# A change to a kernel

A Trainium2 kernel in raw Bass. Each change is traced through the code before it is run; then its result is given, and at the end why.

## The inputs

The reference program's inputs, by name, type and shape:

~~~text
x: float32 [32, 128, 128]
ctx_768: float32 [32, 128, 96]
mask_BxS2_bk0: bool [32, 128]
L0_attn_Wq: float32 [128, 128]
L0_attn_bq: float32 [128]
L0_attn_Wk: float32 [128, 128]
L0_attn_bk: float32 [128]
L0_attn_Wv: float32 [128, 128]
L0_attn_bv: float32 [128]
L0_attn_Wo: float32 [128, 128]
L0_attn_bo: float32 [128]
L0_xattn_Wq: float32 [128, 128]
L0_xattn_bq: float32 [128]
L0_xattn_Wk: float32 [96, 128]
L0_xattn_bk: float32 [128]
L0_xattn_Wv: float32 [96, 128]
L0_xattn_bv: float32 [128]
L0_xattn_Wo: float32 [128, 128]
L0_xattn_bo: float32 [128]
L0_ffn_router_w: float32 [128, 8]
L0_ffn_router_b: float32 [8]
L0_ffn_routed_w1: float32 [8, 128, 64]
L0_ffn_routed_w3: float32 [8, 128, 64]
L0_ffn_routed_w2: float32 [8, 64, 128]
L0_ffn_shared_w1: float32 [2, 128, 64]
L0_ffn_shared_w3: float32 [2, 128, 64]
L0_ffn_shared_w2: float32 [2, 64, 128]
L1_attn_W_attn: float32 [128, 384]
L1_attn_b_attn: float32 [384]
L1_attn_W_proj: float32 [128, 128]
L1_attn_b_proj: float32 [128]
L1_xattn_ln_x_g: float32 [96]
L1_xattn_ln_x_b: float32 [96]
L1_xattn_ln_l_g: float32 [128]
L1_xattn_ln_l_b: float32 [128]
L1_xattn_qn_g: float32 [64]
L1_xattn_kn_g: float32 [64]
L1_xattn_Wq: float32 [128, 128]
L1_xattn_Wkv: float32 [256, 96]
L1_xattn_Wlkv: float32 [256, 128]
L1_xattn_Wo: float32 [128, 128]
L1_xattn_bo: float32 [128]
L1_ffn_router_w: float32 [128, 8]
L1_ffn_router_b: float32 [8]
L1_ffn_w1: float32 [8, 128, 512]
L1_ffn_b1: float32 [8, 512]
L1_ffn_w2: float32 [8, 512, 128]
L1_ffn_b2: float32 [8, 128]
~~~

## The kernel

This version passes the check below. Parts that the changes do not touch are left out, as marked.

~~~python
from contextlib import ExitStack
import math
import numpy as np
import concourse.bass as bass
from concourse import mybir
F32, F32R, U8, I32 = mybir.dt.float32, mybir.dt.float32r, mybir.dt.uint8, mybir.dt.int32
ACT, ALU, AX = mybir.ActivationFunctionType, mybir.AluOpType, mybir.AxisListType
P = 128
B, D, DC = 32, 128, 96
H, DH = 16, 8
GB = 4
NG = B // GB
GT = GB * P
# ... lines 14 to 25 left out
ROW = P + 2
BLANKS = 4
NOWHERE = 1 << 20
AW = ["q", "q2", "k", "k2", "v", "o"]
ATT = {"self": 0, "cross": 1, "causal": 2}
N_WEIGHTS = 3 * len(AW) * P
COL_LATENT = 3 * 4
COL_V0 = COL_LATENT + 6
COL_RELU = COL_V0 + 1
# ... lines 35 to 42 left out
C_ID, C_ONES, C_MASK = 0, P, 5 * P
# ... lines 44 to 62 left out
def phase_semaphores(nc, ctx, phase, kind):
    numbers = sorted(nc.free_semaphores)[-2 * PHASE_SEMS:]
    own, other = (numbers[i * PHASE_SEMS:(i + 1) * PHASE_SEMS] for i in (phase % 2, 1 - phase % 2))
    free = iter(own)
    def sem(name):
        return ctx.enter_context(nc.semaphore(f"{kind}_{name}", num=next(free)))
    return sem, range(other[0], other[-1] + 1)
def batch_columns(tile, it, n):
    return tile[:, bass.ds(it * (8 * P) + n * P, P)]
def load_setup(nc, x, weights, cols, rows, consts, later, sb, sem, ready, routed):
    with ExitStack() as ctx:
        staged = ctx.enter_context(nc.sbuf_tensor("staged_consts", [P, N_CONST_R], F32))
        staged_w = ctx.enter_context(nc.sbuf_tensor("staged_weights", [P, N_WEIGHTS], F32))
        block = ctx.enter_context(nc.Block())
# ... lines 77 to 80 left out
        def _(sp):
            def load_group(sp, G, done):
                sp.dma_start(sb["x"][:, G * GT:(G + 1) * GT].rearrange("p (b d) -> p b d", d=D),
                             x[G * GB:(G + 1) * GB].rearrange("b p d -> p b d")).then_inc(done, 16)
            sp.dma_start(staged[:, :], consts[:, 0:N_CONST_R]).then_inc(consts_in, 16)
            load_group(sp, 0, x_in)
            sp.dma_start(staged_w[:, :], weights).then_inc(weights_in, 16)
            load_group(sp, 1, x_in)
            for G in range(2, NG):
                load_group(sp, G, ready["x"])
            for name, tile, src in later:
                sp.dma_start(sb[tile][:, :], src).then_inc(ready[name], 16)
            sp.wait_ge(blank_made, 2)
            sp.dma_start(routed.rearrange("(p n r) c -> p n (r c)", p=P, r=BLANKS),
                         sb["blank"][:, :, :].rearrange("p r c -> p (r c)").unsqueeze(1)
                         .broadcast_to([P, N_ROUTED // (P * BLANKS), BLANKS * ROW])).then_inc(ready["blank"], 16)
            sp.wait_ge(x_in, 32)
        @block.gpsimd
        def _(pool):
            pool.memset(sb["head_ones"][:, :, :], 0.0).then_inc(ones_zero, 1)
            pool.memset(sb["blank"][:, :, :], 0.0).then_inc(blank_made, 1)
            pool.wait_ge(blank_made, 1)
            pool.memset(sb["blank"][:, :, P].bitcast(I32), NOWHERE).then_inc(blank_made, 1)
            for m in sb["maxes"]:
                pool.memset(m[:, :], 0.0)
            for v in sb["v"]:
                pool.memset(v[:, :, :, :], 0.0)
            pool.wait_ge(ones_zero, 1)
            for j in range(U):
                pool.memset(sb["head_ones"][:, j, DH * j:DH * (j + 1)], 1.0)
        @block.scalar
        def _(act):
            act.dma_start(sb["const"][:, :], consts[:, N_CONST_R:N_CONST]).then_inc(rows_in, 16)
            act.dma_start(sb["cols"][:, :], cols).then_inc(rows_in, 16)
            act.dma_start(sb["rows"][:, :], rows).then_inc(rows_in, 16)
            w_out = weights.rearrange("p (a n c) -> p a n c", n=len(AW), c=P)[:, :, AW.index("o"), :]
            act.dma_start(sb["w_out"][:, :].rearrange("p (a c) -> p a c", c=P), w_out).then_inc(rows_in, 16)
            act.wait_ge(consts_in, 16)
            act.activation(sb["const_r"][:, :], staged[:, :], ACT.Copy)
            act.activation(sb["ident"][:, :], staged[:, C_ID:C_ID + P], ACT.Copy)
        @block.vector
        def _(dve):
# ... lines 123 to 126 left out
            for name in "qk":
# ... lines 128 to 130 left out
                bias, partner_bias = sb["cols"][:, c:c + 1], sb["cols"][:, c + 1:c + 2]
                dve.tensor_tensor(w, w, table(C_TURN, P), ALU.mult).then_inc(turned, 1)
                dve.tensor_tensor(partner, partner, table(C_TURN + P, P), ALU.mult).then_inc(turned, 1)
                dve.tensor_tensor(bias, bias, table(C_TURN_COL, 1), ALU.mult).then_inc(turned, 1)
# ... lines 135 to 138 left out
                dve.tensor_tensor(bias, bias, partner_bias, ALU.add).then_inc(turned, 1)
                made += 2
            dve.wait_ge(turned, made)
            dve.tensor_copy(sb["w_hi"][:, :], staged_w[:, :]).then_inc(split, 1)
            dve.tensor_copy(sb["rows_hi"][:, :], sb["rows"][:, 0:N_ROWS_R]).then_inc(split, 1)
            dve.wait_ge(split, 2)
            dve.tensor_tensor(sb["w_lo"][:, :], staged_w[:, :], sb["w_hi"][:, :].bitcast(F32), ALU.subtract)
            dve.tensor_tensor(sb["rows_lo"][:, :], sb["rows"][:, 0:N_ROWS_R], sb["rows_hi"][:, :].bitcast(F32), ALU.subtract)
ORDERS = {
    "self": {
        "PE": "T s0 f0 m y f1 q^5 s1 k^6 x^7 w k2^6 q2^5 v^4",
        "ACT": "ln^7 m e0 qh^3 xh^7 kh^5 e1",
        "DVE": "m0 a q^5 mo^10 k^6 m1 xl^7 n v^4 k2^6 q2^5",
# ... lines 152 to 160 stand in the diff
        "PE": "s0 k^5 T m y f0 s1 x^6 f1 w q^5 v^4",
        "ACT": "m kh^5 e0 xh^6 e1 k^6 q^5 ln^7 qh^4",
        "DVE": "m0 mo^8 a m1 xl^6 n v^4",
        "POOL": "rs^7 kl^3 q1 q0 km ql^2 bo^4",
    },
    "latent": {
        "PE": "K+2 C^8 T+0 m+0 w-1 f+0 y-2 X^9 s+1 P+5 o-1",
        "ACT": "v+3 sq+3 ax^8 e-1 ac^7 ln^10 oc-2 cp+4 kh+2",
        "DVE": "mc^12 ss+3 M+0 mx^14 d+2 hc^7 hx^8 sp+0 u+3 kl+2 n-1 a-2",
# ... lines 170 to 176 stand in the diff
    def kind(n):
        return kinds[n // B]
    def of_group(G):
        return kinds[G // NG]
    def weight(G, name, rows=P):
        c = (ATT[of_group(G)] * len(AW) + AW.index(name)) * P
        return sb["w_hi"][0:rows, c:c + P], sb["w_lo"][0:rows, c:c + P]
    def bias(G, name):
        c = ATT[of_group(G)] * 4 + AW.index(name)
        return sb["cols"][:, c:c + 1]
    def rows(G, at):
        c = at + ATT[of_group(G)] * P
        return sb["rows"][:, c:c + P]
# ... lines 190 to 196 left out
    def x_group(G, tile="x"):
        return sb[tile][:, G % NG * GT:(G % NG + 1) * GT]
    S, T = bank[:, 0:2 * GT], bank[:, 2 * GT:6 * GT]
    OM, PB = bank[:, 6 * GT:7 * GT], bank[:, 7 * GT:8 * GT]
    def s_bank(u):
        return S[:, (u % 2) * GT:(u % 2 + 1) * GT].rearrange("p (j k) -> p j k", j=U)
    def t_bank(u):
        return T[:, u * GT:(u + 1) * GT]
    AHEAD = {"T": 0, "f0": 0, "f1": 0, "y": -2, "s0": 2, "s1": 2, "m": 1, "w": -1, "e0": 0, "e1": 0, "x0": 0, "x1": 0,
             "m0": 2, "m1": 2, "n": -1, "a": -2, "mc": 1, "q0": 1, "q1": 1, "km2": 2, "km": 3}
    def steps(engine):
        for n in range(-10, NBT + 2):
# ... lines 209 to 219 stand in the diff
        number = {}
        for name, i in steps(engine):
            if name in names:
# ... lines 223 to 229 stand in the diff
    with ExitStack() as ctx:
        def buf(name, shape, dt=F32):
            return ctx.enter_context(nc.sbuf_tensor(f"{kinds[0]}_{name}", shape, dt))
        sem, used_before = phase_semaphores(nc, ctx, phase, kinds[0])
        stats, mean_var = buf("stats", [P, GB, 6]), buf("mean_var", [P, GB, 2])
        var_eps, rstd, power = buf("var_eps", [P, GB]), buf("rstd", [P, GB]), buf("power", [P, GB])
        shift_ln = buf("shift_ln", [P, GB])
        xn = buf("xn", [P, GB, D])
        x_hi, x_lo = buf("x_hi", [P, GT], F32R), buf("x_lo", [P, GT], F32R)
# ... lines 239 to 244 stand in the diff
        full = [buf(f"full{i}", [P, GT]) for i in range(2)]
        kq_hi = [[buf(f"kq_hi{i}{j}", [P, GT], F32R) for j in range(2)] for i in range(2)]
        kq_lo = [[buf(f"kq_lo{i}{j}", [P, GT], F32R) for j in range(2)] for i in range(2)]
# ... lines 248 to 260 left out
        pb_read = sem("pb_read")
        max_done, clipped = sem("max_done"), sem("clipped")
        recip_done, heads_done, x_kept = sem("recip_done"), sem("heads_done"), sem("x_kept")
        power_done, var_done, rstd_made, rstd_done = (sem("power_done"), sem("var_done"), sem("rstd_made"),
                                                      sem("rstd_done"))
# ... lines 266 to 271 stand in the diff
        def rows_of(u):
            return slice(32 * u, 32 * u + 32)
        def batch_cols(n):
            return slice((n % GB) * P, (n % GB + 1) * P)
        def parts_of(G):
            return max(rounded["kh", G], rounded["qh", G]), max(remainders["kl", G], remainders["ql", G])
        @block.tensor
        def _(pe):
            def split_matmul(out, l, r):
                pe.matmul(out, l[0], r[0], start=True, stop=False)
                pe.matmul(out, l[0], r[1], start=False, stop=False)
                return pe.matmul(out, l[1], r[0], start=False, stop=True)
# ... lines 284 to 293 left out
            def scores(n, pair):
                causal = kind(n) == "causal"
# ... lines 296 to 306 left out
            def key_scores(n):
                causal, clip = kind(n) == "causal", kind(n) == "cross"
# ... lines 309 to 349 left out
            def weigh(n):
# ... lines 351 to 353 left out
                pe.wait_ge(neg_max_done, min(n + 3, NBT))
                pe.wait_ge(pb_read, pb_uses["v", n // GB])
# ... lines 356 to 362 left out
            def bank_free(name, i):
                if pb_uses[name, i] > 1:
                    pe.wait_ge(pb_read, pb_uses[name, i] - 1)
# ... lines 366 to 383 left out
            def project(name, G):
                from_context = of_group(G) == "cross" and name != "q"
                bank_free(name, G)
                hi, lo = (c_hi, c_lo) if from_context else (x_hi, x_lo)
                w = weight(G, name, DC if from_context else P)
                if name == "v":
                    for b in range(GB):
                        cols = slice(b * P, (b + 1) * P)
                        mm = split_matmul(PB[:, cols], (hi[:, cols], lo[:, cols]), w)
# ... lines 393 to 400 stand in the diff
                elif step == "y":
                    out_project(i)
                elif step in ("s0", "s1"):
# ... lines 404 to 415 left out
        def _(act):
            def exps(n, pair):
# ... lines 418 to 420 left out
                act.activation(probs[n % 2][:, 2 * pair:2 * pair + 2, :, :].rearrange("p u j q -> p (u j q)"),
                               T[:, 2 * pair * GT:(2 * pair + 2) * GT], ACT.Exp, scale=scale).then_inc(exp_done, 1)
            def copy_neg_max(n):
# ... lines 424 to 426 left out
                act.activation(neg_max[n % 2][:, :], OM, ACT.Copy).then_inc(neg_max_done, 1)
            def full_free(engine, G, i):
                if G > 0:
                    engine.wait_ge(hi_done, rounded[("kh", "qh")[i], G - 1])
                    engine.wait_ge(lo_done, remainders[("kl", "ql")[i], G - 1])
            def evict(name, G):
# ... lines 433 to 435 left out
                act.activation(full[i][:, :], PB, ACT.Identity, bias=bias(G, name)).then_inc(pb_read, 1)
            def hi_of(G, i):
# ... lines 438 to 441 left out
                else:
                    act.wait_ge(pb_read, pb_uses["kq"[i], G])
                act.activation(kq_hi[i][G % 2][:, :], full[i][:, :], ACT.Copy).then_inc(hi_done, 1)
            def layernorm(G):
# ... lines 446 to 448 left out
                for b in range(GB):
                    op = act.activation(xn[:, b, :], x_of(GB * G + b), ACT.Identity,
                                        scale=rstd[:, b:b + 1], bias=shift_ln[:, b:b + 1])
                op.then_inc(xn_done, 1)
            def round_inputs(G):
                act.wait_ge(x_transposed, G + 1)
                act.activation(x_hi[:, :], PB, ACT.Copy).then_inc(x_hi_done, 1)
# ... lines 456 to 463 stand in the diff
                elif step in ("k", "q"):
                    evict(step, i)
                elif step in ("kh", "qh"):
                    hi_of(i, "kq".index(step[0]))
                elif step == "xh":
                    round_inputs(i)
                elif step == "ch":
# ... lines 471 to 474 left out
        def _(dve):
            def head_max(n, pair):
# ... lines 477 to 480 left out
                dve.tensor_reduce(out.rearrange("p j u -> p u j"), S.rearrange("p (u j k) -> p u j k", u=2, j=U),
                                  AX.X, ALU.max, negate=True).then_inc(max_done, 1)
            def clip_scores(n, pair):
                dve.wait_ge(keyed, 2 * (n - B0) + pair + 1)
                t = T[:, 2 * pair * GT:(2 * pair + 2) * GT]
                dve.tensor_scalar(t, t, CLAMP / scale, -CLAMP / scale, ALU.min, ALU.max).then_inc(clipped, 1)
# ... lines 487 to 493 left out
            def rotate(name, G):
# ... lines 495 to 499 left out
                dve.scalar_tensor_tensor(dst[:, :, :], PB.rearrange("p (b t) -> p b t", t=P), bias(G, name),
                                         (sin if second else cos).unsqueeze(1).broadcast_to([P, GB, P]),
                                         ALU.add, ALU.mult).then_inc(pb_read, 1)
            def values(G):
# ... lines 504 to 511 left out
                op.then_inc(pb_read, 1)
            def moments(G):
                if of_group(G) == "self" and G >= 2:
                    dve.wait_ge(x_ready, 16 * (NG - 2))
                if G >= NG:
                    dve.wait_ge(pb_read, pb_uses["y", GB * (G - NG) + GB - 1])
# ... lines 518 to 526 left out
            def input_lo(G):
                dve.wait_ge(x_hi_done, G + 1)
                dve.tensor_tensor(x_lo[:, :], PB, x_hi[:, :].bitcast(F32), ALU.subtract).then_inc(pb_read, 1)
# ... lines 530 to 536 stand in the diff
                dve.wait_ge(lo_done, remainders[("kl", "ql")[i], G])
                c = 2 * (G % NG) + i
                dve.tensor_reduce(sb["lo_sums"][:, c:c + 1], kq_lo[i][G % 2][:, :].bitcast(F32),
                                  AX.X, ALU.add).then_inc(lo_summed, 1)
            def add_output(n):
# ... lines 542 to 549 stand in the diff
                elif step == "n":
                    normalise(i)
                elif step == "a":
# ... lines 553 to 568 left out
        def _(pool):
# ... lines 570 to 582 left out
            def add_bias(G):
                pool.wait_ge(xn_done, G + 1)
                if of_group(G) == "cross":
                    pool.wait_ge(x_kept, 16 * (G - G0 + 1))
                x = x_group(G)
                pool.tensor_tensor(x, x, rows(G, 0).unsqueeze(1).broadcast_to([P, GB, P]), ALU.add).then_inc(biased, 1)
            def turned(G, i):
                last = max(pb_uses["kq"[i], G], pb_uses[("k2", "q2")[i], G])
                pool.wait_ge(pb_read, last)
                if G > 0:
                    pool.wait_ge(hi_done, rounded[("kh", "qh")[i], G - 1])
# ... lines 594 to 596 left out
            def lo_of(G, i):
                pool.wait_ge(hi_done, rounded[("kh", "qh")[i], G])
                if G > 1:
                    pool.wait_ge(shifted, 2 * (GB * G - GB))
                    if of_group(G - 2) == "cross":
                        pool.wait_ge(lo_summed, sums[("ks", "qs")[i], G - 2])
                pool.tensor_tensor(kq_lo[i][G % 2][:, :], full[i][:, :], kq_hi[i][G % 2][:, :].bitcast(F32),
                                   ALU.subtract).then_inc(lo_done, 1)
            def mask(n, out, src, done):
                pool.tensor_tensor(out[n % 2][:, :, :],
                                   src[(n // GB) % 2][:, batch_cols(n)].bitcast(F32).unsqueeze(1).broadcast_to([P, U, P]),
                                   slots.unsqueeze(2).broadcast_to([P, U, P]), ALU.mult).then_inc(done, 1)
# ... lines 609 to 621 left out
            def clip_max(n):
                pool.wait_ge(max_done, 2 * n + 2)
                pool.sem_inc(passed, 1)
# ... lines 625 to 632 stand in the diff
                elif step in ("q0", "q1"):
                    mask_queries(i, int(step[1]))
                elif step in ("kt", "qt"):
                    turned(i, "kq".index(step[0]))
                elif step in ("km2", "km"):
                    mask_keys(i)
                elif step in ("kl", "ql"):
                    lo_of(i, "kq".index(step[0]))
                elif step == "rs":
# ... lines 642 to 647 stand in the diff
                for G in range(NG):
                    if G0:
                        sp.wait_ge(pb_read, pb_uses["y", B0 - B + GB * G + GB - 1])
                    sp.dma_start(x_group(G, "x_before"), x_group(G)).then_inc(x_kept, 16)
                    if G > 0:
# ... lines 653 to 730 stand in the diff
    H1, H3, GATE, YT, TR, LG = ps[0:2], ps[2:4], ps[4], ps[5], ps[6], ps[7]
    cr = sb["const_r"]
    table = lambda c, n: sb["const"][:, c - N_CONST_R:c - N_CONST_R + n]
    first_wins = table(C_DESCEND, E0).unsqueeze(1).broadcast_to([P, GB, E0])
    router_b = sb["rows"][:, R_ROUTER0:R_ROUTER0 + E0]
    WU = 2 * NB * P
    NH = 3
    with ExitStack() as ctx:
        def buf(name, shape, dt=F32):
            return ctx.enter_context(nc.sbuf_tensor(f"ffn0_{name}", shape, dt))
        sem, used_before = phase_semaphores(nc, ctx, phase, "ffn0")
        raw = sb["raw_ffn0"]
        w_hi, w_lo = buf("w_hi", [P, WU + E0], F32R), buf("w_lo", [P, WU + E0], F32R)
# ... lines 744 to 751 left out
        top, first = buf("top", [P, 2, GB]), buf("first", [P, GB])
# ... lines 753 to 765 left out
        y_summed, y_back = sem("y_summed"), sem("y_back")
        x_hi_done, x_lo_done, e_done, g_done = sem("x_hi_done"), sem("x_lo_done"), sem("e_done"), sem("g_done")
        silu_done, gate_copied, y_copied = sem("silu_done"), sem("gate_copied"), sem("y_copied")
# ... lines 769 to 787 stand in the diff
            return hidden[k % 2] if k < NB - 1 else hidden[2]
        @block.tensor
        def _(pe):
            def split_matmul(out, l, r, start=True, stop=True):
                pe.matmul(out, l[0], r[0], start=start, stop=False)
                pe.matmul(out, l[0], r[1], start=False, stop=False)
                return pe.matmul(out, l[1], r[0], start=False, stop=stop)
            def weight(c, width=P):
                return w_hi[:, c:c + width], w_lo[:, c:c + width]
            def xs(n, cols=slice(0, GT)):
                return x_hi[n % 2][:, cols], x_lo[n % 2][:, cols]
            def up(it, n, k):
# ... lines 800 to 804 left out
                split_matmul(H1[i % 2][:, :], weight(k * P), xs(n)).then_inc(h1_made, 1)
                if i - 1 > 0:
                    pe.wait_ge(product_done, it * (2 * NB) + (i - 1))
                split_matmul(H3[i % 2][:, :], weight((NB + k) * P), xs(n)).then_inc(h3_made, 1)
# ... lines 809 to 854 left out
            def slot(it, n):
                if there(it, n + 1) and not there(it, n):
                    transpose_x(it, n + 1)
                for k in range(NB):
                    if there(it, n):
                        up(it, n, k)
                        if k < NB - 1:
                            spread_gate(it, n, k)
                    if k == 0 and there(it, n) and there(it, n + 1):
                        transpose_x(it, n + 1)
                    if k >= 2 and there(it, n):
                        down(it, n, k - 2)
                    elif k < 2 and there(it, n - 1):
                        down(it, n - 1, NB + k - 2)
                    if k == 1 and there(it, n + 1):
                        make_logits(it, n + 1)
                    if k == 3 and there(it, n - 1):
                        transpose_back(it, n - 1)
                    if k == NB - 1 and there(it, n + 1):
                        transpose_gates(it, n + 1)
# ... lines 875 to 877 left out
        def _(act):
# ... lines 879 to 892 left out
            def normalise(it, G):
# ... lines 894 to 896 left out
                for b in range(GB):
                    op = act.activation(xn[:, b, :], columns(it, G, b, P), ACT.Identity, bias=shift_ln[:, b:b + 1],
                                        scale=rstd[:, b:b + 1])
                op.then_inc(xn_done, 1)
            def slot(it, n):
                for k in range(NB):
                    if k == 0 and not there(it, n) and there(it, n + 1):
                        input_hi(it, n + 1)
                    if there(it, n):
                        make_silu(it, n, k)
                        if k < NB - 1:
                            copy_gate(it, n, k)
                    if k == 0 and there(it, n) and there(it, n + 1):
                        input_hi(it, n + 1)
                    if k == 1 and there(it, n - 1):
                        act.wait_ge(y_summed, it * (2 * NB) + (NB * n))
                        if n - 1 > 0:
                            act.wait_ge(y_back, it * 2 + (n - 1))
                        copy(y[:, :], YT[:, :], y_copied)
                    if k == 3 and there(it, n + 2):
                        normalise(it, n + 2)
                    if k == NB - 1 and there(it, n + 1):
                        act.wait_ge(g_transposed, it * 2 + (n + 2))
                        if n - 1 >= 0:
                            act.wait_ge(gate_spread, it * (2 * NB - 2) + ((NB - 1) * n))
                        copy(g_parts[(n + 1) % 2][:, :], LG[0:2 * E0, :], g_done)
# ... lines 923 to 932 left out
        def _(dve):
# ... lines 934 to 949 left out
            def route(it, n, steps):
                base = RS * n
                for s in steps:
# ... lines 953 to 958 left out
                    if base + s > 0:
                        dve.wait_ge(routed, it * (2 * RS) + (base + s))
# ... lines 961 to 986 left out
                    elif s == 16:
                        op = dve.tensor_tensor(shares[:, :, :, :], one_hot[:, :, :, :],
                                               two[:, :, :].unsqueeze(3).broadcast_to([P, 2, GB, E0]), ALU.mult)
# ... lines 990 to 992 left out
                        op = dve.tensor_copy(gate_parts[:, :, 0:E0], gates[:, :, :])
                    else:
# ... lines 995 to 1001 stand in the diff
                    dve.wait_ge(shift_done, it * 2 + G)
                for b in range(GB):
                    dve.bn_stats(stats[:, b, :], columns(it, G, b, P)).then_inc(stats_done, 1)
# ... lines 1005 to 1014 left out
            def input_lo(it, n):
                dve.wait_ge(x_hi_done, it * 2 + (n + 1))
                dve.tensor_tensor(x_lo[n % 2][:, :], TR[:, :], x_hi[n % 2][:, :].bitcast(F32), ALU.subtract)\
                    .then_inc(x_lo_done, 1)
            def slot(it, n):
                for k in range(NB):
                    if k == 0 and not there(it, n) and there(it, n + 1):
                        input_lo(it, n + 1)
                    if there(it, n):
                        make_product(it, n, k)
# ... lines 1025 to 1030 stand in the diff
                    if k == 2 and there(it, n + 1):
                        route(it, n + 1, range(7, 13))
                    if k == 2 and there(it, n + 2):
                        shift(it, n + 2)
                    if k == 3 and there(it, n + 1):
                        route(it, n + 1, range(13, RS))
                    if k == NB - 1 and there(it, n - 1):
                        dve.wait_ge(y_back, it * 2 + n)
                        dve.wait_ge(xn_done, it * 2 + n)
                        x = columns(it, n - 1)
                        dve.tensor_tensor(x, TR[:, :], x, ALU.add).then_inc(x_added, 1)
            dve.wait_ge(split, 2)
            dve.tensor_tensor(w_lo[:, 0:WU], raw[:, 0:WU], w_hi[:, 0:WU].bitcast(F32), ALU.subtract)
            dve.tensor_tensor(w_lo[:, WU:], raw[:, 3 * NB * P:], w_hi[:, WU:].bitcast(F32), ALU.subtract).then_inc(split_lo, 1)
            run(dve, slot)
        @block.gpsimd
        def _(pool):
# ... lines 1048 to 1067 left out
            def second_exp(it, n):
                pool.wait_ge(routed, it * (2 * RS) + (RS * n + 13))
# ... lines 1070 to 1072 left out
            def slot(it, n):
                for k in range(NB):
                    if k >= 1 and there(it, n):
                        gate_hidden(it, n, k - 1)
                    if k == 1 and there(it, n + 2):
                        reciprocal_deviation(it, n + 2)
                    if k == 2 and there(it, n + 1):
                        second_exp(it, n + 1)
            pool.sem_clear(used_before)
# ... lines 1082 to 1085 left out
def relu_experts(nc, phase, sb, ps, ready, w, routed, returned, out):
    X = sb["x"]
# ... lines 1088 to 1091 left out
    PB = 2 * GB
# ... lines 1093 to 1102 left out
    NX, NY, NW = 8, 4, 4
    with ExitStack() as ctx:
        def buf(name, shape, dt=F32):
            return ctx.enter_context(nc.sbuf_tensor(f"relu_{name}", shape, dt))
        sem, used_before = phase_semaphores(nc, ctx, phase, "relu")
# ... lines 1108 to 1111 left out
        rows = [buf(f"rows{i}", [P, 2, GB, ROW]) for i in range(4)]
        x_t = [buf(f"x_t{i}", [P, GT]) for i in range(2)]
        logits, rest, match = buf("logits", [P, PB, E1]), buf("rest", [P, PB, E1]), buf("match", [P, PB, E1])
        top, first = buf("top", [P, 2, PB]), buf("first", [P, PB])
# ... lines 1116 to 1118 left out
        base, ranked, chosen = buf("base", [P, E1]), buf("ranked", [P, PB, E1]), buf("chosen", [P, 2, PB, E1])
        place = buf("place", [P, 2, PB])
        place_i = [buf(f"place_i{i}", [P, 2, PB], I32) for i in range(2)]
        count, fill = buf("count", [P, E1]), buf("fill", [P, E1, E1])
# ... lines 1123 to 1131 left out
        w_hi = [buf(f"w_hi{i}", [P, F1], F32R) for i in range(2)]
        w_lo = [buf(f"w_lo{i}", [P, F1], F32R) for i in range(2)]
# ... lines 1134 to 1147 left out
        y_summed, y_t_done, y_back, y_done = sem("y_summed"), sem("y_t_done"), sem("y_back"), sem("y_done")
        y_sent = [sem(f"y_sent{i}") for i in range(NY)]
# ... lines 1150 to 1154 left out
        block = ctx.enter_context(nc.Block())
        @block.tensor
        def _(pe):
# ... lines 1158 to 1566 left out
def latent_attention(nc, phase, sb, ps, t, ready):
    kc, HL, DL = DC, 2, D // 2
    X = sb["x"]
    TR, PL, PC, KT, S, T, O, M = ps
    cr, cols = sb["const_r"], sb["cols"]
    ident, ident_r = sb["ident"][:, :], cr[:, C_ID:C_ID + P]
# ... lines 1573 to 1587 left out
    def count(engine, names):
        number = {}
        for name, i in steps(engine):
            if name in names:
                number[name, i] = len(number) + 1
        return number
    m_uses, tr_uses = count("PE", ("m", "o", "y")), count("PE", ("X", "C"))
    rounded, remainders = count("DVE", ("hx", "hc")), count("POOL", ("lx", "lc"))
    with ExitStack() as ctx:
        def buf(name, shape, dt=F32):
            return ctx.enter_context(nc.sbuf_tensor(f"latent_{name}", shape, dt))
        sem, used_before = phase_semaphores(nc, ctx, phase, "latent")
        raw = sb["raw_xattn1"]
        w_hi, w_lo = buf("w_hi", [P, 5 * P], F32R), buf("w_lo", [P, 5 * P], F32R)
        wo = raw[:, 5 * P:6 * P]
# ... lines 1603 to 1646 left out
        block = ctx.enter_context(nc.Block())
# ... lines 1648 to 1656 left out
            def split_matmul(out, l, r, start=True, stop=True):
                pe.matmul(out, l[0], r[0], start=start, stop=False)
                pe.matmul(out, l[0], r[1], start=False, stop=False)
                return pe.matmul(out, l[1], r[0], start=False, stop=stop)
# ... lines 1661 to 1738 left out
            for step, i in steps("PE"):
# ... lines 1740 to 1745 left out
        def _(act):
# ... lines 1747 to 1790 left out
            def normalise_inputs(G):
# ... lines 1792 to 1794 left out
                for b in range(GB):
                    op = act.activation(xn[:, b, :], x_of(GB * G + b), ACT.Identity, scale=rstd[:, GB + b:GB + b + 1],
                                        bias=shift_ln[:, b:b + 1])
# ... lines 1798 to 1805 left out
            act.activation(mask_rows[:, :], sb["mask_by_row"][:, :], ACT.Identity, scale=-MASKED,
                           bias=masked[:, :]).then_inc(masks_made, 1)
# ... lines 1808 to 1814 left out
        def _(dve):
# ... lines 1816 to 1894 left out
            def key_lo(n):
# ... lines 1896 to 1908 left out
            for step, i in steps("DVE"):
# ... lines 1910 to 1915 left out
        def _(pool):
# ... lines 1917 to 1948 left out
            def query_lo(n):
# ... lines 1950 to 1952 left out
                pool.tensor_tensor(q_lo[n % 4][:, :], q_heads[:, :, :].rearrange("p h q -> p (h q)"),
                                   q_hi[n % 4][:, :].bitcast(F32), ALU.subtract).then_inc(q_lo_done, 1)
# ... lines 1955 to 1960 left out
            def add_bias(G):
                pool.wait_ge(x_normal, G + 1)
                x = X[:, G * GT:(G + 1) * GT]
                pool.tensor_tensor(x, x, bo.unsqueeze(1).broadcast_to([P, GB, P]), ALU.add).then_inc(biased, 1)
            pool.sem_clear(used_before)
# ... lines 1966 to 1978 left out
        def _(sp):
            for G in range(NG):
                if G > 0:
                    sp.wait_ge(c_normal, G)
                sp.dma_start(ctx_in[:, :, :], t["ctx_768"][G * GB:(G + 1) * GB, :, :].rearrange("b p d -> p b d"))\
                    .then_inc(ctx_loaded, 16)
def decoder(nc, t, out):
    with ExitStack() as ctx:
        def buf(name, shape, dt=F32):
            return ctx.enter_context(nc.sbuf_tensor(name, shape, dt))
        def sem(name):
            return ctx.enter_context(nc.semaphore(name))
        sb = {
            "x": buf("x_all", [P, B * D]),
            "const_r": buf("const_r", [P, N_CONST_R], F32R),
            "ident": buf("ident", [P, P]),
            "const": buf("const", [P, N_CONST - N_CONST_R]),
            "cols": buf("cols", [P, N_COLS]),
# ... lines 1997 to 2002 left out
        sb["raw_xattn1"] = buf("raw_xattn1", [P, W_LATENT])
        bank = ctx.enter_context(nc.psum_tensor("bank", [P, 8 * GT], F32))[:, :]
# ... lines 2005 to 2010 stand in the diff
            def buf(name, shape, dt=F32):
                return early.enter_context(nc.sbuf_tensor(name, shape, dt))
            sb.update({
                "w_hi": buf("w_hi", [P, N_WEIGHTS], F32R),
                "w_lo": buf("w_lo", [P, N_WEIGHTS], F32R),
# ... lines 2016 to 2021 left out
            load_setup(nc, t["x"], t["weights"], t["cols"], t["rows"], t["consts"],
                       [("ffn0", "raw_ffn0", t["w_ffn0"]), ("xattn1", "raw_xattn1", t["w_xattn1"]),
                        ("xattn1", "mask_by_row", t["mask_by_row"]), ("xattn1", "mask_by_col", t["mask_by_col"])],
                       sb, sem, ready, routed)
            with ExitStack() as kept:
# ... lines 2027 to 2038 stand in the diff
    c[:, C_ID:C_ID + P] = eye
    for u in range(U):
# ... lines 2041 to 2060 left out
    for n, table in enumerate((hidden.T, hidden)):
        for half in range(2):
            rows = table[half * P // 2:(half + 1) * P // 2]
# ... lines 2064 to 2067 left out
    ch = np.arange(D)
# ... lines 2069 to 2078 left out
def packed(i):
    ch = np.arange(D)
# ... lines 2081 to 2084 left out
    wq, wk, wv, wo = (i["L0_attn_" + n].T for n in ("Wq", "Wk", "Wv", "Wo"))
    bq, bk = i["L0_attn_bq"], i["L0_attn_bk"]
    w = [wq, wq[:, half], wk, wk[:, half], wv, wo]
    cols = [bq, bq[half], bk, bk[half]]
# ... lines 2089 to 2104 left out
    rows = bo + [xa["bo"]] + bv + [i["L0_ffn_router_b"], i["L1_ffn_router_b"]]
# ... lines 2106 to 2109 left out
    w_ffn1 = np.concatenate([i["L1_ffn_w1"], i["L1_ffn_w2"].reshape(E1, C1, P, D).transpose(0, 2, 1, 3).reshape(E1, P, F1)],
# ... lines 2111 to 2140 left out
~~~

## The check

Each version is built for the chip and then run in the instruction-level simulator with its race detector on. The run must end, and the outputs must be finite and agree with the reference within bounds. A version can fail by a data race, a semaphore race, a deadlock, NaN or inf, wrong values, a read of memory that it has not written, or a refusal by the build. The simulator fills memory that was never written with NaN and refuses most reads of bytes that still belong to an earlier tile.

## Change 1, to the kernel above

~~~diff
--- before.py
+++ after.py
@@ -152,9 +152,9 @@
         "POOL": "qt^3 bo^6 rs^8 kl^2 km2 kt^4 q1 ql^2 q0",
     },
     "cross": {
-        "PE": "T s0 k^3 m y x^4 f0 w q^3 f1 s1 c^4 v^3",
-        "ACT": "m xh^4 kh^3 e0 q^3 qh^3 e1 ch^4 ln^5 k^4",
-        "DVE": "cs^3 cl^3 x0 mo^7 a x1 m0 xl^4 n m1 qs^1 ks^2 v^3",
+        "PE": "T s0 k^3 m y x^4 f0 w q^3 f1 s1 c^4 v^3 gv!4 gy!3 gb!2",
+        "ACT": "m xh^4 kh^3 e0 q^3 qh^3 e1 ch^4 ln^5 k^4 gv!4",
+        "DVE": "cs^3 cl^3 x0 mo^7 a x1 m0 xl^4 n m1 qs^1 ks^2 v^3 gk!5 gl!4 gy!3 gz!3 gb!2",
         "POOL": "kl^1 ql^1 mc q1 q0 km bo^2 rs^5",
     },
     "causal": {
@@ -170,7 +170,7 @@
         "POOL": "cn^8 rs^11 ql+1 bo^8 iv+3 lx^7 lc^7",
     },
 }
-def attention(nc, phase, kinds, sb, bank, context=None, x_ready=None):
+def attention(nc, phase, kinds, sb, bank, context=None, x_ready=None, uniform=None):
     NBT, NGT = len(kinds) * B, len(kinds) * NG
     scale = float(DH) ** -0.5
     KEY, QUERY = 0, 1
@@ -209,11 +209,17 @@
             found = []
             for number, k in enumerate(kinds):
                 order = ORDERS[k][engine].split()
+                whole = sum("!" not in step for step in order)
                 for place, step in enumerate(order):
+                    if "!" in step:
+                        name, _, left = step.partition("!")
+                        if n == NBT - int(left):
+                            found.append((1 + place, number, name, 0))
+                        continue
                     name, _, lead = step.partition("^")
                     first = n + int(lead) if lead else n + AHEAD[name]
                     if first // B == number and not (lead and first % GB):
-                        found.append((place / len(order), number, name, first // GB if lead else first))
+                        found.append((place / whole, number, name, first // GB if lead else first))
             for _, _, name, i in sorted(found):
                 yield name, i
     def count(engine, names):
@@ -223,7 +229,7 @@
                 number[name, i] = len(number) + 1
         return number
     PIECES = ("k", "k2", "q", "q2", "v")
-    pb_uses = count("PE", ("y", "x", "c") + PIECES)
+    pb_uses = count("PE", ("y", "x", "c", "gv", "gy", "gb") + PIECES)
     projections = count("PE", PIECES)
     rounded, remainders = count("ACT", ("kh", "qh")), count("POOL", ("kl", "ql"))
     turns, sums = count("POOL", ("kt", "qt")), count("DVE", ("ks", "qs"))
@@ -239,6 +245,11 @@
         if "cross" in kinds:
             ctx_in = buf("ctx_in", [P, GB, DC])
             c_hi, c_lo = buf("c_hi", [DC, GT], F32R), buf("c_lo", [DC, GT], F32R)
+            key_hi, key_lo = buf("key_hi", [DC, B], F32R), buf("key_lo", [DC, B], F32R)
+            v_mean, v_hi, v_lo = buf("v_mean", [P, B]), buf("v_hi", [P, B], F32R), buf("v_lo", [P, B], F32R)
+            zeros, bad, found = buf("zeros", [P, 2 * NG]), buf("bad", [P, 1]), buf("found", [P, 1])
+            ones, y_mean = buf("ones", [P, P]), buf("y_mean", [B, D])
+            y_rows = [buf(f"y_rows{i}", [P, GT]) for i in range(2)]
         if "self" in kinds:
             by_cos = [buf(f"by_cos{i}", [P, GB, P]) for i in range(2)]
             by_sin = [buf(f"by_sin{i}", [P, GB, P]) for i in range(2)]
@@ -266,6 +277,12 @@
         full_done, lo_done, k_masked, q_masked = sem("full_done"), sem("lo_done"), sem("k_masked"), sem("q_masked")
         max_clipped, biased, lo_summed = sem("max_clipped"), sem("biased"), sem("lo_summed")
         ctx_loaded = sem("ctx_loaded")
+        keys_summed, keys_split, mean_made, mean_split = (sem("keys_summed"), sem("keys_split"), sem("mean_made"),
+                                                          sem("mean_split"))
+        y_made, y_kept, y_sent, y_back, kept_done = (sem("y_made"), sem("y_kept"), sem("y_sent"), sem("y_back"),
+                                                     sem("kept_done"))
+        ones_set, bad_summed, bad_spread, found_done = (sem("ones_set"), sem("bad_summed"), sem("bad_spread"),
+                                                        sem("found_done"))
         block = ctx.enter_context(nc.Block())
         B0 = kinds.index("cross") * B if "cross" in kinds else NBT
         G0 = B0 // GB
@@ -393,8 +410,23 @@
                 else:
                     mm = split_matmul(PB, w, (hi[:, :], lo[:, :]))
                 mm.then_inc(projected, 1)
+            def mean_of_values():
+                pe.wait_ge(keys_split, 2)
+                bank_free("gv", 0)
+                split_matmul(PB[:, 0:B], weight(NGT - 1, "v", DC), (key_hi[:, :], key_lo[:, :])).then_inc(mean_made, 1)
+            def mean_output():
+                pe.wait_ge(mean_split, 3)
+                bank_free("gy", 0)
+                split_matmul(PB[0:B, 0:D], (v_hi[:, :], v_lo[:, :]), weight(NGT - 1, "o")).then_inc(y_made, 1)
+            def spread_bad():
+                pe.wait_ge(bad_summed, 2)
+                pe.wait_ge(ones_set, 1)
+                bank_free("gb", 0)
+                pe.matmul(PB[:, 0:1], ones[:, :], bad[:, :], start=True, stop=True).then_inc(bad_spread, 1)
             for step, i in steps("PE"):
-                if step == "T":
+                if step[0] == "g":
+                    {"gv": mean_of_values, "gy": mean_output, "gb": spread_bad}[step]()
+                elif step == "T":
                     key_scores(i)
                 elif step in ("f0", "f1"):
                     shift(i, int(step[1]))
@@ -456,8 +488,16 @@
             def round_context(G):
                 act.wait_ge(c_transposed, G - G0 + 1)
                 act.activation(c_hi[:, :], PB[0:DC, :], ACT.Copy).then_inc(c_hi_done, 1)
+            def keep_mean():
+                act.wait_ge(mean_made, 1)
+                act.activation(v_mean[:, :], PB[:, 0:B], ACT.Identity, scale=1.0 / P,
+                               bias=sb["cols"][:, COL_V0:COL_V0 + 1]).then_inc(pb_read, 1)
+                act.wait_ge(pb_read, pb_uses["gv", 0])
+                act.activation(v_hi[:, :], v_mean[:, :], ACT.Copy).then_inc(mean_split, 2)
             for step, i in steps("ACT"):
-                if step in ("e0", "e1"):
+                if step == "gv":
+                    keep_mean()
+                elif step in ("e0", "e1"):
                     exps(i, int(step[1]))
                 elif step == "m":
                     copy_neg_max(i)
@@ -530,7 +570,7 @@
             def context_sums(G):
                 dve.wait_ge(c_hi_done, G - G0 + 1)
                 dve.tensor_reduce(sb["key_sums"][:, G % NG * GB:(G % NG + 1) * GB],
-                                  PB[0:DC, :].rearrange("p (b k) -> p b k", k=P), AX.X, ALU.add)
+                                  PB[0:DC, :].rearrange("p (b k) -> p b k", k=P), AX.X, ALU.add).then_inc(keys_summed, 1)
             def context_lo(G):
                 dve.tensor_tensor(c_lo[:, :], PB[0:DC, :], c_hi[:, :].bitcast(F32), ALU.subtract).then_inc(pb_read, 1)
             def sum_lo(G, i):
@@ -542,8 +582,32 @@
                 dve.wait_ge(out_projected, n + 1)
                 dve.wait_ge(biased, n // GB + 1)
                 dve.tensor_tensor(x_of(n), PB[:, 0:P], x_of(n), ALU.add).then_inc(pb_read, 1)
+            def split_keys():
+                dve.wait_ge(keys_summed, NG)
+                dve.tensor_copy(key_hi[:, :], sb["key_sums"][:, :]).then_inc(keys_split, 1)
+                dve.wait_ge(keys_split, 1)
+                dve.tensor_tensor(key_lo[:, :], sb["key_sums"][:, :], key_hi[:, :].bitcast(F32), ALU.subtract)\
+                    .then_inc(keys_split, 1)
+            def mean_lo():
+                dve.wait_ge(mean_split, 2)
+                dve.tensor_tensor(v_lo[:, :], v_mean[:, :], v_hi[:, :].bitcast(F32), ALU.subtract).then_inc(mean_split, 1)
+            def keep_output():
+                dve.wait_ge(y_made, 1)
+                dve.tensor_tensor(y_mean[:, :], PB[0:B, 0:D], rows(NGT - 1, 0)[0:B, :], ALU.add).then_inc(pb_read, 1)
+            def find_bad():
+                dve.wait_ge(lo_summed, 2 * NG)
+                dve.tensor_scalar(zeros[:, :], sb["lo_sums"][:, :], 0.0, None, ALU.mult).then_inc(bad_summed, 1)
+                dve.wait_ge(bad_summed, 1)
+                dve.tensor_reduce(bad[:, :], zeros[:, :], AX.X, ALU.add).then_inc(bad_summed, 1)
+            def set_flag():
+                dve.wait_ge(bad_spread, 1)
+                dve.tensor_copy(found[:, :], PB[:, 0:1]).then_inc(pb_read, 1)
+                dve.wait_ge(pb_read, pb_uses["gb", 0])
+                dve.tensor_tensor(sb["flag"][:, :], found[:, :], found[:, :], ALU.not_equal)
             for step, i in steps("DVE"):
-                if step in ("x0", "x1"):
+                if step[0] == "g":
+                    {"gk": split_keys, "gl": mean_lo, "gy": keep_output, "gz": find_bad, "gb": set_flag}[step]()
+                elif step in ("x0", "x1"):
                     clip_scores(i, int(step[1]))
                 elif step in ("m0", "m1"):
                     head_max(i, int(step[1]))
@@ -625,8 +689,15 @@
                 m = maxes[n % 2][:, :].rearrange("p (j s) -> p j s", s=P + 1)[:, :, 0:P:32]
                 pool.tensor_scalar(m, m, CLAMP / scale, -CLAMP / scale, ALU.min, ALU.max).then_inc(max_clipped, 1)
             pool.sem_clear(used_before)
+            def add_mean(G):
+                pool.wait_ge(y_back, 16 * (G + 1))
+                pool.wait_ge(x_kept, 16 * NG)
+                x = sb["x_before"][:, G * GT:(G + 1) * GT]
+                pool.tensor_tensor(x, x, y_rows[G % 2][:, :], ALU.add).then_inc(kept_done, 1)
             pool.memset(power[:, :], -0.5).then_inc(power_done, 1)
             pool.wait_ge(power_done, 1)
+            if "cross" in kinds:
+                pool.memset(ones[:, :], 1.0).then_inc(ones_set, 1)
             for step, i in steps("POOL"):
                 if step == "mc":
                     clip_max(i)
@@ -642,6 +713,9 @@
                     reciprocal_deviation(i)
                 elif step == "bo":
                     add_bias(i)
+            if "cross" in kinds:
+                for G in range(NG):
+                    add_mean(G)
         if "cross" in kinds:
             @block.sync
             def _(sp):
@@ -653,78 +727,14 @@
                         sp.wait_ge(c_transposed, G)
                     sp.dma_start(ctx_in[:, :, :], context[G * GB:(G + 1) * GB, :, :].rearrange("b p d -> p b d"))\
                         .then_inc(ctx_loaded, 16)
-def uniform_guard(nc, phase, sb, ps):
-    a = ATT["cross"]
-    wv, wo = (slice((a * len(AW) + AW.index(n)) * P, (a * len(AW) + AW.index(n) + 1) * P) for n in "vo")
-    with ExitStack() as ctx:
-        def buf(name, shape, dt=F32):
-            return ctx.enter_context(nc.sbuf_tensor(f"guard_{name}", shape, dt))
-        sem, used_before = phase_semaphores(nc, ctx, phase, "guard")
-        key_hi, key_lo = buf("key_hi", [DC, B], F32R), buf("key_lo", [DC, B], F32R)
-        zeros, bad, ones, flag = buf("zeros", [P, 2 * NG]), buf("bad", [P, 1]), buf("ones", [P, P]), ps[0][:, 256:257].bitcast(I32)
-        found = buf("found", [P, 1])
-        v_mean, v_hi, v_lo = buf("v_mean", [P, B]), buf("v_hi", [P, B], F32R), buf("v_lo", [P, B], F32R)
-        y = buf("y", [B, D])
-        steps, ones_set, means_made, mean_copied = sem("steps"), sem("ones_set"), sem("means_made"), sem("mean_copied")
-        y_made, y_spread, y_added = sem("y_made"), sem("y_spread"), sem("y_added")
-        block = ctx.enter_context(nc.Block())
-        @block.gpsimd
-        def _(pool):
-            pool.sem_clear(used_before)
-            pool.memset(ones[:, :], 1.0).then_inc(ones_set, 1)
-        @block.vector
-        def _(dve):
-            dve.tensor_copy(key_hi[:, :], sb["key_sums"][:, :]).then_inc(steps, 1)
-            dve.tensor_scalar(zeros[:, :], sb["lo_sums"][:, :], 0.0, None, ALU.mult).then_inc(steps, 1)
-            dve.wait_ge(steps, 2)
-            dve.tensor_tensor(key_lo[:, :], sb["key_sums"][:, :], key_hi[:, :].bitcast(F32), ALU.subtract)\
-                .then_inc(steps, 1)
-            dve.tensor_reduce(bad[:, :], zeros[:, :], AX.X, ALU.add).then_inc(steps, 1)
-            dve.wait_ge(means_made, 1)
-            dve.tensor_copy(found[:, :], ps[1][:, 0:1]).then_inc(steps, 1)
-            dve.wait_ge(mean_copied, 2)
-            dve.tensor_tensor(v_lo[:, :], v_mean[:, :], v_hi[:, :].bitcast(F32), ALU.subtract).then_inc(steps, 1)
-            dve.wait_ge(steps, 6)
-            dve.tensor_tensor(flag[:, :], found[:, :], found[:, :], ALU.not_equal).then_inc(steps, 1)
-            dve.wait_ge(y_made, 1)
-            dve.tensor_tensor(y[:, :], ps[2][0:B, 0:D], sb["rows"][0:B, a * P:(a + 1) * P], ALU.add)\
-                .then_inc(steps, 1)
-            for g in range(NG):
-                dve.wait_ge(y_spread, g + 1)
-                cols = slice(g * GT, (g + 1) * GT)
-                dve.tensor_tensor(sb["x_before"][:, cols], ps[1 + g % 7][:, :], sb["x_before"][:, cols], ALU.add)\
-                    .then_inc(y_added, 1)
-            dve.wait_ge(steps, 8)
-            dve.wait_ge(y_added, NG)
-            dve.copy_predicated(sb["x"][:, :], flag.broadcast_to([P, B * D]), sb["x_before"][:, :])
-        @block.tensor
-        def _(pe):
-            def split_matmul(out, l, r):
-                pe.matmul(out, l[0], r[0], start=True, stop=False)
-                pe.matmul(out, l[0], r[1], start=False, stop=False)
-                return pe.matmul(out, l[1], r[0], start=False, stop=True)
-            pe.wait_ge(ones_set, 1)
-            pe.wait_ge(steps, 4)
-            split_matmul(ps[0][:, 0:B], (sb["w_hi"][0:DC, wv], sb["w_lo"][0:DC, wv]), (key_hi[:, :], key_lo[:, :]))
-            pe.matmul(ps[1][:, 0:1], ones[:, :], bad[:, :], start=True, stop=True).then_inc(means_made, 1)
-            pe.wait_ge(steps, 6)
-            split_matmul(ps[2][0:B, 0:D], (v_hi[:, :], v_lo[:, :]), (sb["w_hi"][:, wo], sb["w_lo"][:, wo]))\
-                .then_inc(y_made, 1)
-            pe.wait_ge(steps, 8)
-            for b in range(B):
-                if b == 7 * GB:
-                    pe.wait_ge(y_added, 1)
-                mm = pe.matmul(ps[1 + (b // GB) % 7][:, (b % GB) * P:(b % GB + 1) * P],
-                               sb["ident"][0:B, b:b + 1].broadcast_to([B, P]), y[:, :], start=True, stop=True)
-                if b % GB == GB - 1:
-                    mm.then_inc(y_spread, 1)
-        @block.scalar
-        def _(act):
-            act.wait_ge(means_made, 1)
-            act.activation(v_mean[:, :], ps[0][:, 0:B], ACT.Identity, scale=1.0 / P,
-                           bias=sb["cols"][:, COL_V0:COL_V0 + 1]).then_inc(mean_copied, 1)
-            act.wait_ge(mean_copied, 1)
-            act.activation(v_hi[:, :], v_mean[:, :], ACT.Copy).then_inc(mean_copied, 1)
+                sp.wait_ge(pb_read, pb_uses["gy", 0])
+                sp.dma_start(uniform, y_mean[:, :]).then_inc(y_sent, 16)
+                sp.wait_ge(y_sent, 16)
+                for G in range(NG):
+                    if G > 1:
+                        sp.wait_ge(kept_done, G - 1)
+                    sp.dma_start(y_rows[G % 2][:, :], uniform[G * GB:(G + 1) * GB, :].rearrange("b d -> (b d)").unsqueeze(0)
+                                 .broadcast_to([P, GT])).then_inc(y_back, 16)
 def gated_experts(nc, phase, sb, ps, ready):
     NB = E0 // 2 + 1
     X = sb["x"]
@@ -769,19 +779,15 @@
         stats_done, mean_done, shift_done, xn_done = sem("stats_done"), sem("mean_done"), sem("shift_done"), sem("xn_done")
         routed, x_added = sem("routed"), sem("x_added")
         product_done, gated, shared_done = sem("product_done"), sem("gated"), sem("shared_done")
+        chosen = sem("chosen")
         constants, var_done, rstd_done, passed = sem("constants"), sem("var_done"), sem("rstd_done"), sem("passed")
         RS = 20
         block = ctx.enter_context(nc.Block())
         def run(engine, slot):
-            for n in range(-2, 2):
-                slot(0, n)
-            with engine.Fori(0, 2) as it:
-                for n in range(2, 4):
-                    slot(it, n)
-            for n in range(6, NG + 1):
+            for n in range(-2, NG + 1):
                 slot(0, n)
         def there(it, G):
-            return not isinstance(it, int) or 0 <= G < NG
+            return 0 <= G < NG
         def columns(it, G, b=0, width=GT):
             return X[:, bass.ds(it * (2 * GT) + G * GT + b * P, width)]
         def hidden_of(n, k):
@@ -995,7 +1001,11 @@
                         op = dve.tensor_tensor(gate_parts[:, :, E0:2 * E0], gates[:, :, :],
                                                gate_parts[:, :, 0:E0].bitcast(F32), ALU.subtract)
                     op.then_inc(routed, 1)
+            def choose(it, G):
+                dve.copy_predicated(columns(it, G), sb["flag"][:, :].broadcast_to([P, GT]),
+                                    sb["x_before"][:, bass.ds(it * (2 * GT) + G * GT, GT)]).then_inc(chosen, 1)
             def moments(it, G):
+                dve.wait_ge(chosen, it * 2 + (G + 1))
                 if G > 0:
                     dve.wait_ge(mean_done, it * (2 * GB) + (GB * G))
                     dve.wait_ge(rstd_done, it * 2 + G)
@@ -1025,6 +1035,7 @@
                     if k == 0 and there(it, n) and there(it, n + 1):
                         input_lo(it, n + 1)
                     if k == 0 and there(it, n + 2):
+                        choose(it, n + 2)
                         moments(it, n + 2)
                     if k == 1 and there(it, n + 1):
                         route(it, n + 1, range(0, 7))
@@ -2005,6 +2016,7 @@
         ps = [bank[:, i * GT:(i + 1) * GT] for i in range(8)]
         ready = {name: sem(f"{name}_weights_in") for name in ("x", "blank", "ffn0", "xattn1")}
         routed = nc.dram_tensor("routed", (N_ROUTED, ROW), F32, kind="Internal").ap()
+        uniform = nc.dram_tensor("uniform", (B, D), F32, kind="Internal").ap()
         returned = nc.dram_tensor("returned", (2 * B * P, D), F32, kind="Internal").ap()
         sb["blank"] = buf("blank", [P, BLANKS, ROW])
         with ExitStack() as early:
@@ -2027,12 +2039,12 @@
                 sb["x_before"] = kept.enter_context(nc.sbuf_tensor("x_before", [P, B * D], F32))
                 sb["key_sums"] = kept.enter_context(nc.sbuf_tensor("key_sums", [DC, B], F32))
                 sb["lo_sums"] = kept.enter_context(nc.sbuf_tensor("lo_sums", [P, 2 * NG], F32))
-                attention(nc, 0, ("self", "cross"), sb, bank, t["ctx_768"], ready["x"])
-                uniform_guard(nc, 1, sb, ps)
-            gated_experts(nc, 2, sb, ps, ready)
-            attention(nc, 3, ("causal",), sb, bank)
-        latent_attention(nc, 4, sb, ps, t, ready)
-        relu_experts(nc, 5, sb, ps, ready, t["w_ffn1"], routed, returned, out)
+                sb["flag"] = kept.enter_context(nc.sbuf_tensor("flag", [P, 1], I32))
+                attention(nc, 0, ("self", "cross"), sb, bank, t["ctx_768"], ready["x"], uniform)
+                gated_experts(nc, 1, sb, ps, ready)
+            attention(nc, 2, ("causal",), sb, bank)
+        latent_attention(nc, 3, sb, ps, t, ready)
+        relu_experts(nc, 4, sb, ps, ready, t["w_ffn1"], routed, returned, out)
 def shape_constants():
     c = np.zeros((P, N_CONST), np.float32)
     eye = np.eye(P, dtype=np.float32)
~~~

### Trace

1. Hunks in order.
- `ORDERS["cross"]`: PE gains `gv!4 gy!3 gb!2`, ACT `gv!4`, DVE `gk!5 gl!4 gy!3 gz!3 gb!2`.
- `attention` gains `uniform`; `steps` learns `!` and divides by `whole`; `pb_uses` counts gv, gy, gb.
- New cross buffers: `key_hi/lo`, `v_mean/hi/lo`, `zeros`, `bad`, `found`, `ones`, `y_mean`, two `y_rows`. Thirteen new semaphores.
- PE, ACT and DVE get the guard's steps on bank PB. `context_sums` increments `keys_summed`.
- Pool sets `ones` and ends with `add_mean`. SP sends `y_mean` to `uniform` and broadcasts it back.
- `uniform_guard` goes. `gated_experts` is unrolled, gains `choose` and `chosen`, and now runs while `x_before` and `flag` are live. Phases become 0 to 4.

2. Schedule. NBT = 64 and `range(-10, 66)` visits 59 to 62 once each. A `!` step gets key `1 + place`, above every `place / whole` below 1, so it comes last in its n. `whole` excludes `!` steps, so the old fractions are unchanged. gk falls at 59, gv and gl at 60, gy and gz at 61, gb at 62. No older printed step starts with "g", so the `step[0] == "g"` branch catches only the new ones.

3. Are inputs ready in program order? `cs^3` for the last group (first = 60) sits at n = 57, before gk at 59; `keys_summed` reaches NG = 8. `ks^2` and `qs^1` for it sit at 58 and 59, before gz at 61; `lo_summed` reaches 16. Every `lo_sums` column `2 * (G % NG) + i` is written by then.

4. PB sharing. Each new use has one reader increment: gv by ACT `v_mean`, gy by `keep_output`, gb by the copy to `found`. `bank_free` makes PE wait for all earlier uses: at n = 60 the use before gv is y(58), read by DVE `a` at 60, ahead of gl. At 61, y(59) comes before gy; at 62, y(60) before gb. A count of `pb_uses["gv", 0]` therefore cannot be met by a later use's increment, since the later matmul waits for it. The body of `out_project` is left out.

5. Can 60 to 62 deadlock? DVE gl waits for `mean_split` 2 from ACT, which waits for `mean_made` from PE. PE gv waits for `keys_split` 2, made by DVE at 59, and for PB reads made by DVE before gl. PE's own steps at 60 need s(62), clips of 60 and normalise of earlier batches; the DVE and ACT steps for those precede gl and ACT gv at 60. PE gy needs `mean_split` 3, set by gl one slot earlier. PE gb needs `bad_summed` 2 from gz at 61. No cycle appears in the printed order.

6. Same-engine reads. ACT waits on `pb_read` before reading `v_mean`; DVE waits on `keys_split` 1, `bad_summed` 1 and `pb_uses["gb", 0]` before reading its own results. `v_lo` needs both ACT results; `mean_split` 2 comes from the second, issued after the wait that covered the first. `flag` is written in this block and read only in the next phase.

7. `.then_inc(mean_split, 2)` is the only printed compute increment of 2. The Trainium skill's front page states that compute semaphores increment by 1. Does this refuse the build? Nothing printed shows a check of that value, and the counts 2 then 3 match the waits if it is taken as written. It stays a risk.

8. Operands. gv: lhsT [96,128], rhs [96,32], out [128,32]. gy: lhsT [128,32], rhs [128,128], out [32,128]. gb: [128,128] by [128,1]. All fit PB's 2 KiB bank and each group starts with `start=True`. Pool touches only SBUF tiles: `ones`, `x_before`, `y_rows`. `set_flag` writes I32 in SBUF. The masked copy's inputs all start at partition 0.

9. DRAM round trip. SP waits for `pb_uses["gy", 0]`, thus for `y_mean`, then sends and waits for `y_sent` 16 before reading `uniform`, so the dependent DMA is ordered. `y_rows`: G = 0, 1 go free; G = 2 waits `kept_done` 1, add_mean(0); G = 7 waits 6, add_mean(5). Each reuse of a slot is covered.

10. `y_back` is shared by two loads in flight: G = 0 and G = 1. Pool waits 16 for G = 0. The Trainium skill's DMA page warns that such a wait can pass on a mix of both loads' partial counts, since the engines finish independently. On the chip this is a genuine weakness. Whether the simulator counts a DMA's 16 as one step is not printed. `x_kept` gives evidence: load 1 is issued after y(7) is read, with no wait on load 0's completion, while `add_bias` waits 16, and that version passed. The same queue (SP) issues both loads in both cases. The risk stays but is lowered.

11. `add_mean` waits `x_kept` 128, so all of `x_before` has landed and its DMAs are done before Pool overwrites it. Values: `x_before` column b*D+d gains y[b, d] on every partition, as the identity-broadcast matmul did before.

12. `gated_experts`. The old run used n = -2..1, then the loop with 2, 3 at offset `it`, then 6..8; the new one is -2..8 with `it` = 0, giving the same counts and columns. `there` is now false outside 0..7, which the loop's n never left. `choose(0, n+2)` starts at n = -2 with group 0 and runs just before `moments`, which waits `chosen` G+1. ACT's `normalise` reads that group only after the deviation and shift derived from those moments. The residual add comes slots later. Pool finished `x_before` in phase 0's block, before these reads.

13. The removed guard's waits went with its own buffers. Parities still alternate 0, 1, 0, 1, 0; `attention` clears the other half at its start, and the printed `gated_experts` and `latent_attention` do the same. PHASE_SEMS is left out, so the room for thirteen more names cannot be counted. `x_before` holds 16 KiB through phase 1, and attention gains about 6 KiB; neither total can be formed from the printed lines.

14. Weighing. No certain fault follows from the printed lines. Possible ones, in the order met: semaphore or SBUF room and the increment of 2 at build, then the shared `y_back`. The riskiest new access is Pool's read of `y_rows`, ordered by `pool.wait_ge(y_back, 16 * (G + 1))` if a DMA's increments arrive whole and in queue order. The forecast is a pass.

Verdict before the run: it passes the check (chance of passing: 68 in 100).

### Result

The version failed with a semaphore race.

~~~text
SemaphoreRace: Pool (I-8719) waits for semaphore $179 self_y_back >= 16, which can be met by SP (I-8778) (incremented it to 16) and also by SP (I-8779) (incremented it to 32): on hardware the wait may pass after either.
~~~

## Trying a fix

Step 10 found it: Pool's I-8719 is `add_mean(0)`, waiting for `y_back` 16, while SP's I-8778 and I-8779 are loads 0 and 1, both in flight. SP must wait for each load before issuing the next; a second semaphore would need uncounted room.

~~~diff
--- before.py
+++ after.py
@@ -734,4 +734,6 @@
                     if G > 1:
                         sp.wait_ge(kept_done, G - 1)
+                    if G > 0:
+                        sp.wait_ge(y_back, 16 * G)
                     sp.dma_start(y_rows[G % 2][:, :], uniform[G * GB:(G + 1) * GB, :].rearrange("b d -> (b d)").unsqueeze(0)
                                  .broadcast_to([P, GT])).then_inc(y_back, 16)
~~~

Load G now starts only after loads 0 to G-1 have given all their increments, so none of its own can stand in for theirs in Pool's wait. SP waits only for loads it has already issued, hence no cycle, and `kept_done` still guards the two slots. No semaphore or space is added. The remaining risk is a later fault hidden so far, in the unrolled `gated_experts` or its masked copy; a pass is likely. Chance of passing: 85 in 100.

The patched version passed the check.

The pass confirms that the one added wait clears the message; the patched version was not run on a chip. The wait cures the fault but adds more order than needed: loads G and G + 1 no longer overlap, though a load may still run beside an add. "a second semaphore would need uncounted room" is false: `y_kept` is created, never used, and could have counted one slot's loads.

## Why change 1 failed

The deciding rule stands in the Trainium skill's DMA page: a DMA's 16 is the sum of separate engine completions, so a wait for the first of two loads in flight on one semaphore can pass on increments of the second; it is safe if the second counts on another semaphore, or if its increments are ordered after that wait or after the first load's increments. Before the change `uniform_guard` spread the mean by matmuls that incremented `y_spread`, with no DMA. Results on a chip could be wrong too: mixed partial counts can pass the wait, and Pool could add unfilled or older `y_rows` (not run).

The trace in hindsight. Step 10 reached the right pair and then dismissed it: "The risk stays but is lowered." It leaned on `x_kept` having passed and on one queue issuing both loads. Queue order is no completion order, by the DMA page step 10 itself cites. The precedent is also not the same case: SP waits `pb_read` for that group's last `y` before each `x_kept` copy, while loads 0 and 1 of `y_rows` had no wait between them. The printed lines do not show what made `x_kept` acceptable, so its pass could not clear `y_back`.

Step 14 then rested the pass on increments that "arrive whole and in queue order", which the page denies. Step 9 is right, but covers only the DRAM round trip and buffer reuse. Step 7's `.then_inc(mean_split, 2)` is untouched by the patch, and the patched version passed the build and simulator.

To carry over. When several DMAs count on one semaphore, as in a double buffer, check whether a later one can be in flight while a consumer waits for an earlier one. In a double buffer a slot-reuse wait does not separate the counts of adjacent loads. Waiting for each load before issuing the next does, and one semaphore per slot does if each reload follows the previous consumer.
